# A change to a kernel

A Trainium2 kernel in raw Bass for eight cores. Each change is traced through the code before it is run; then its result is given, and at the end why.

## The inputs

From the reference program:

~~~python
kernel_name = 'mk_seq_postln_d1_jaxref_2048_bd54ba'
def setup_inputs(seed: int = 0):
    np.random.seed(seed)
    _w = jnp.asarray
    def _L0_attn_setup():
        import jax, jax.numpy as jnp
        import numpy as np
        B, T, D = (4, 2048, 2048)
        HS, NH, NG = (128, 16, 4)
        R = NH // NG
        key = jax.random.key(seed)
        ks = jax.random.split(key, 8)
        s = 0.02
        return {'x': jax.random.normal(ks[0], (B, T, D), dtype=jnp.float32), 'WQ': jax.random.normal(ks[1], (HS * NH, D), dtype=jnp.float32) * s, 'bQ': jax.random.normal(ks[2], (HS * NH,), dtype=jnp.float32) * s, 'WK': jax.random.normal(ks[3], (HS * NG, D), dtype=jnp.float32) * s, 'bK': jax.random.normal(ks[4], (HS * NG,), dtype=jnp.float32) * s, 'WV': jax.random.normal(ks[5], (HS * NG, D), dtype=jnp.float32) * s, 'bV': jax.random.normal(ks[6], (HS * NG,), dtype=jnp.float32) * s, 'proj': jax.random.normal(ks[7], (HS * NH, D), dtype=jnp.float32) * s}
    _L0_attn_in = _L0_attn_setup()
    def _L0_ffn_setup():
        import jax, jax.numpy as jnp
        import numpy as np
        HIDDEN = 2048
        INTER = 5632
        B, S = (2, 2048)
        def _ternary(key, shape):
            return jax.random.randint(key, shape, -1, 2).astype(jnp.float32)
        key = jax.random.key(seed)
        ks = jax.random.split(key, 7)
        x = jax.random.normal(ks[0], (B, S, HIDDEN), dtype=jnp.float32)
        gate_w = _ternary(ks[1], (INTER, HIDDEN))
        up_w = _ternary(ks[2], (INTER, HIDDEN))
        down_w = _ternary(ks[3], (HIDDEN, INTER))
        gate_s = jax.random.uniform(ks[4], (INTER,), minval=0.01, maxval=0.1, dtype=jnp.float32)
        up_s = jax.random.uniform(ks[5], (INTER,), minval=0.01, maxval=0.1, dtype=jnp.float32)
        down_s = jax.random.uniform(ks[6], (HIDDEN,), minval=0.01, maxval=0.1, dtype=jnp.float32)
        return {'x': x, 'gate_w': gate_w, 'up_w': up_w, 'down_w': down_w, 'gate_s': gate_s, 'up_s': up_s, 'down_s': down_s}
    _L0_ffn_in = _L0_ffn_setup()
    _d = {
        "L0_attn_x": _L0_attn_in["x"],
        "L0_attn_WQ": _L0_attn_in["WQ"],
        "L0_attn_bQ": _L0_attn_in["bQ"],
        "L0_attn_WK": _L0_attn_in["WK"],
        "L0_attn_bK": _L0_attn_in["bK"],
        "L0_attn_WV": _L0_attn_in["WV"],
        "L0_attn_bV": _L0_attn_in["bV"],
        "L0_attn_proj": _L0_attn_in["proj"],
        "L0_ffn_gate_w": _L0_ffn_in["gate_w"],
        "L0_ffn_up_w": _L0_ffn_in["up_w"],
        "L0_ffn_down_w": _L0_ffn_in["down_w"],
        "L0_ffn_gate_s": _L0_ffn_in["gate_s"],
        "L0_ffn_up_s": _L0_ffn_in["up_s"],
        "L0_ffn_down_s": _L0_ffn_in["down_s"],
    }
    _x0 = _d["L0_attn_x"]
    _d["L0_attn_x"] = jax.random.normal(jax.random.fold_in(jax.random.key(seed), 1), (2, 4096, 2048), dtype=_x0.dtype)
    del _x0
    return _d
~~~

## The kernel

This version passes the check below. Parts that the changes do not touch are left out, as marked.

~~~python
import math
import numpy as np
import ml_dtypes
import concourse.bass as bass
import concourse.mybir as mybir
from concourse.bass_utils import run_bass_kernel_spmd
F32 = mybir.dt.float32
BF16 = mybir.dt.bfloat16
AF = mybir.ActivationFunctionType
OP = mybir.AluOpType
AX = mybir.AxisListType
D = 2048
CT = 16
DQ = 512
T = 4096
NQ = 1024
NT = 8
IT = 44
EPS = 1e-5
RSQ = math.sqrt(128.0)
# ... lines 21 to 23 left out
class Prog:
    def __init__(self, nc):
# ... lines 26 to 29 left out
        self.own = {"tensor": "pe", "vector": "ve", "scalar": "se", "gpsimd": "ge"}
    def sem(self, name):
# ... lines 32 to 35 left out
    def op(self, eng, fn, waits=(), inc=True):
        name = self.sem(self.own[eng]) if inc else None
        self.q[eng].append((fn, [w for w in waits if w is not None], name, 1))
        if not inc:
            return None
        self.cnt[name] += 1
        return (name, self.cnt[name])
    def pe(self, fn, waits=(), inc=False):
        return self.op("tensor", fn, waits, inc)
    def ve(self, fn, waits=(), inc=True):
        return self.op("vector", fn, waits, inc)
    def se(self, fn, waits=(), inc=True):
        return self.op("scalar", fn, waits, inc)
    def dma(self, eng, fn, sem, waits=()):
        name = self.sem(sem)
        self.q[eng].append((fn, [w for w in waits if w is not None], name, 16))
        self.cnt[name] += 16
        return (name, self.cnt[name])
    def wait(self, eng, waits):
        self.q[eng].append((None, [w for w in waits if w is not None], None, 0))
    def emit(self):
        with self.nc.Block() as blk:
            for eng, items in self.q.items():
                def body(e, items=items):
                    seen = {}
                    for fn, waits, name, k in items:
                        for s, v in waits:
                            if seen.get(s, 0) < v:
                                e.wait_ge(self.sems[s], v)
                                seen[s] = v
                        if fn is not None:
                            ins = fn(e)
                            if name is not None:
                                ins.then_inc(self.sems[name], k)
                start = {"sync": blk.sync, "gpsimd": blk.gpsimd, "scalar": blk.scalar,
                                 "tensor": blk.tensor, "vector": blk.vector}[eng]
                start(body)
def build_program():
    nc = bass.Bass("TRN2", target_bir_lowering=False)
    def din(name, shape, dt=F32):
        return nc.dram_tensor(name, shape, dt, kind="ExternalInput").ap()
    xT = din("xT", [NT, 128, CT, 512])
    xq = din("xq", [NT, 128, D])
    wkd = din("wkd", [128, CT, DQ])
    wvd = din("wvd", [128, CT, DQ])
    wqd = din("wqd", [CT, 128, 4, DQ])
    prd = din("prd", [4, 4, 128, 4, 512])
    gud = din("gud", [IT, 128, 2, CT, 128])
    dnd = din("dnd", [4, 11, 128, 4, 512])
    bkd = din("bkd", [128, 4])
    bqd = din("bqd", [128, 4, 4])
    bqr = din("bqr", [4, DQ])
    bvr = din("bvr", [1, DQ])
    gsd = din("gsd", [128, IT])
    usd = din("usd", [128, IT])
    dsd = din("dsd", [1, D])
    mskd = din("mskd", [128, 512], BF16)
    idbd = din("idbd", [128, 128], BF16)
    outd = nc.dram_tensor("outd", [NQ, D], F32, kind="ExternalOutput").ap()
    x1fd = nc.dram_tensor("x1fd", [NQ, D], F32, kind="Internal").ap()
    out_r = outd.rearrange("(q p) o -> q p o", p=128)
    x1f_r = x1fd.rearrange("(q p) o -> q p o", p=128)
# ... lines 98 to 133 stand in the diff
        t = sb(name, shape, dt, o)
        o += -(-math.prod(shape) * size // 32) * 32 / KB
        return t
    gsc = small("gsc", [IT])
    usc = small("usc", [IT])
    bkc = small("bkc", [4])
    bqc = small("bqc", [4])
    bq16 = small("bq16", [4, 4])
    idb = small("idb", [128], BF16, 2)
    mx = small("mx", [2, 8])
    nmx = small("nmx", [NT])
    sm = small("sm", [NT, 2])
    rec = small("rec", [NT])
    st = small("st", [2, 4, 6])
    mv = small("mv", [2, 2])
    ve_ = small("vpe", [2])
    lnv = small("lnv", [2])
    rstd = small("rstd", [2])
    st2 = sb("st2", [NT, 4, 6], F32, 204)
    mv2 = sb("mv2", [NT, 2], F32, 205)
    lv2 = sb("lv2", [NT, 3], F32, 205.25)
    assert o <= 207.8
    bank = [nc.alloc_psum_tensor("pb%d" % i, [128, 512], F32) for i in range(8)]
# ... lines 157 to 419 stand in the diff
            tm = P.pe(lambda e, d=d: e.transpose(
# ... lines 421 to 552 stand in the diff
    t_out = []
    gate_end = [t_h[IT - 1][0], t_h[IT - 1][1]]
    def down(ch):
        nonlocal t_x1r
        t_ds[ch] = P.dma("sync", lambda e, ch=ch: e.dma_start(
            out=dsb[ch % 2][:], in_=dsd[:, ch * 512:(ch + 1) * 512].broadcast_to([128, 512])),
            "ds%d" % (ch % 2), att_end + [t_add[NT - 1]] if ch >= 2 else att_end)
        t_x1r = P.dma("sync", lambda e, ch=ch: e.dma_start(
            out=x1r[:], in_=x1f_c[:, :, ch * 512:(ch + 1) * 512]), "x1r",
            [t_st1[i] for i in range(NT)] + (gate_end if ch == 0 else [t_add[NT - 1]]))
# ... lines 563 to 569 stand in the diff
        for it in range(cut):
            s = ch * 11 + it // 4
            for tt in range(NT):
                hw = t_h[IT - 5] if it == 0 else (t_h[IT - 1] if it == IT - 4 else [])
                tm = mm(tt, it, [t_dT[s], bf[tt] if it == 0 else None, *hw], it % 4 == 3 and tt == NT - 1)
            if it % 4 == 3:
                t_dT_free[s] = tm
                if s + 8 < 44:
                    load_dT(s + 8, [tm])
        t_st = [None] * NT
        for tt in range(NT):
            for it in range(cut, IT):
                s = ch * 11 + it // 4
                hw = t_h[IT - 1] if it == IT - 4 else []
                tm = mm(tt, it, [t_dT[s], *hw] if it % 4 == 0 else (), it == IT - 1)
            t_st[tt] = bf[tt] = P.ve(lambda e, tt=tt: e.scalar_tensor_tensor(
                out=y2[:, tt, ch * 512:(ch + 1) * 512], in0=bank[tt][:], scalar=1.0,
                in1=dsb[ch % 2][:], op0=OP.mult, op1=OP.mult), [tm, t_ds[ch], *(gate_end if ch == 0 else ())])
            if ch == 3:
                ta = P.ve(lambda e, tt=tt: e.tensor_add(
                    y2[:, tt, ch * 512:(ch + 1) * 512], y2[:, tt, ch * 512:(ch + 1) * 512],
                    x1r[:, tt, :]), [t_st[tt], t_x1r])
                tb = P.ve(lambda e, tt=tt: e.bn_stats(
                    out=st2[:, tt, ch, :], in_=y2[:, tt, ch * 512:(ch + 1) * 512]), [ta])
                t1 = P.ve(lambda e, tt=tt: e.bn_aggr(
                    out=mv2[:, tt, :], in_=st2[:, tt].rearrange("p a s -> p (a s)")), [tb])
                t1 = P.ve(lambda e, tt=tt: e.tensor_scalar(
                    out=lv2[:, tt, 0:1], in0=mv2[:, tt, 1:2], scalar1=float(EPS), scalar2=None,
                    op0=OP.add), [t1])
                t1 = P.se(lambda e, tt=tt: e.activation(
                    out=lv2[:, tt, 1:2], in_=lv2[:, tt, 0:1], func=AF.Ln), [t1])
                t1 = P.se(lambda e, tt=tt: e.activation(
                    out=lv2[:, tt, 2:3], in_=lv2[:, tt, 1:2], func=AF.Exp, scale=-0.5), [t1])
                npart = 4 if tt == NT - 1 else 1
                w = D // npart
                for q in range(npart):
                    tn = P.ve(lambda e, tt=tt, q=q, w=w: e.tensor_scalar(
                        out=y2[:, tt, q * w:(q + 1) * w], in0=y2[:, tt, q * w:(q + 1) * w],
                        scalar1=mv2[:, tt, 0:1], scalar2=lv2[:, tt, 2:3],
                        op0=OP.subtract, op1=OP.mult), [t1])
                    t_out.append(P.dma("sync", lambda e, tt=tt, q=q, w=w: e.dma_start(
                        out=out_r[tt][:, q * w:(q + 1) * w], in_=y2[:, tt, q * w:(q + 1) * w]),
                        "out", [tn]))
        s0 = ch * 11 + cut // 4
        for s in range(s0, ch * 11 + 11):
            t_dT_free[s] = tm
            if s + 8 < 44:
                load_dT(s + 8, [tm])
        if ch < 3:
            for tt in range(NT):
                t_add[tt] = P.ve(lambda e, tt=tt: e.tensor_add(
                    y2[:, tt, ch * 512:(ch + 1) * 512], y2[:, tt, ch * 512:(ch + 1) * 512],
                    x1r[:, tt, :]), [t_st[tt], t_x1r])
                P.ve(lambda e, tt=tt: e.bn_stats(
                    out=st2[:, tt, ch, :], in_=y2[:, tt, ch * 512:(ch + 1) * 512]), [t_add[tt]])
    for ch in range(4):
        down(ch)
    P.wait("sync", [t_out[-1]])
# ... lines 628 to 632 left out
def kernel(L0_attn_x, L0_attn_WQ, L0_attn_bQ, L0_attn_WK, L0_attn_bK,
# ... lines 634 to 642 left out
    wkd = con(WK.reshape(DQ, CT, 128).transpose(2, 1, 0))
    wvd = con(WV.reshape(DQ, CT, 128).transpose(2, 1, 0))
    wqd = con(WQ.reshape(4, DQ, CT, 128).transpose(2, 3, 0, 1))
    prd = con(proj.reshape(4, 4, 128, 4, 512).transpose(1, 3, 2, 0, 4))
    g4 = arr(L0_ffn_gate_w).reshape(IT, 128, CT, 128).transpose(0, 3, 2, 1)
    u4 = arr(L0_ffn_up_w).reshape(IT, 128, CT, 128).transpose(0, 3, 2, 1)
    gud = con(np.stack([g4, u4], axis=2))
    dnd = con(arr(L0_ffn_down_w).reshape(4, 512, 11, 4, 128).transpose(0, 2, 4, 3, 1))
    bQ = arr(L0_attn_bQ)
    shared = dict(
        wkd=wkd, wvd=wvd, wqd=wqd, prd=prd, gud=gud, dnd=dnd,
        bkd=con(arr(L0_attn_bK).reshape(4, 128).T),
        bqd=con(bQ.reshape(4, 4, 128).transpose(2, 1, 0)),
        bqr=con(bQ.reshape(4, DQ)),
        bvr=con(arr(L0_attn_bV).reshape(1, DQ)),
        gsd=con(arr(L0_ffn_gate_s).reshape(IT, 128).T),
        usd=con(arr(L0_ffn_up_s).reshape(IT, 128).T),
        dsd=con(arr(L0_ffn_down_s).reshape(1, D)),
        idbd=np.eye(128, dtype=f32).astype(ml_dtypes.bfloat16))
    in_maps = []
    for c in range(8):
# ... lines 664 to 666 left out
        xb = x[b].reshape(NT, 4, 128, D)[:, tiles].reshape(NT, 512, CT, 128)
# ... lines 668 to 671 left out
        in_maps.append(dict(shared, xT=xTc, xq=con(x[b][own].reshape(NT, 128, D)), mskd=con(m)))
# ... lines 673 to 679 left out
~~~

## The check

Each version is built for the chip and then run in the instruction-level simulator with its race detector on. The run must end, and the outputs must be finite and agree with the reference within bounds. A version can fail by a data race, a semaphore race, a deadlock, NaN or inf, wrong values, a read of memory that it has not written, or a refusal by the build. The simulator fills memory that was never written with NaN and refuses most reads of bytes that still belong to an earlier tile. The race detector takes semaphore waits and drains, with what follows from them, as order. Queue order serves between TensorE's matmuls and transposes, except in the row-tile case below; on another engine it does not order a compute instruction's write after an earlier compute instruction's read, whatever the distance. It also counts as data races, when nothing orders them, two engines on one PSUM bank and 32-partition quadrant, reads included; two matmuls from different row tiles of one tiling mode into one bank and quadrant; and two Pool instructions in which different Q7 cores both read or both write the same 16 partitions, the cores being counted from each operand's start partition. A wait on an engine's compute instruction covers its earlier compute instructions. Most reads of SBUF or PSUM bytes last written under another tensor's name are refused, padding included.

## Change 1, to the kernel above

~~~diff
--- before.py
+++ after.py
@@ -98,36 +98,40 @@
     x1f_c = x1fd.rearrange("(q p) o -> p q o", p=128)
     def sb(name, shape, dt, kb):
         return nc.alloc_sbuf_tensor_at(name, [128] + shape, dt, offset=BASE + int(kb * KB))
-    kT = [sb("kTl", [4, 4, 512], BF16, 152), sb("kTh", [4, 4, 512], BF16, 32)]
-    vv = [sb("vvl", [16, 512], BF16, 168), sb("vvh", [16, 512], BF16, 48)]
-    xown = sb("xown", [CT, 512], BF16, 0)
-    stg = [sb("stg0", [4, 512], F32, 16), sb("stg1", [4, 512], F32, 24)]
-    wk = sb("wk", [CT, DQ], BF16, 64)
-    wv = sb("wv", [CT, DQ], BF16, 80)
-    wqs = sb("wqs", [CT, DQ], BF16, 96)
-    xch = [sb("xch0", [CT, 512], BF16, 112), sb("xch1", [CT, 512], BF16, 128)]
+    KV = [80, 88, 96, 104, 112, 120, 24, 16]
+    kT = [sb("kT%d" % j, [4, 512], BF16, KV[j]) for j in range(NT)]
+    vv = [sb("vv%d" % j, [4, 512], BF16, KV[j] + 4) for j in range(NT)]
+    wk = sb("wk", [CT, DQ], BF16, 0)
+    wv = sb("wv", [CT, DQ], BF16, 64)
+    wqs = sb("wqs", [CT, DQ], BF16, 152)
+    xown = sb("xown", [CT, 512], BF16, 16)
+    xown4 = sb("xown4", [CT, 128], BF16, 192)
+    xch = [sb("xch0", [CT, 512], BF16, 32), sb("xch1", [CT, 512], BF16, 48)]
+    stg = [sb("stg%d" % i, [4, 512], F32, 168 + 8 * i) for i in range(3)]
+    pjs = sb("pjs", [4, D], BF16, 128)
     qT = sb("qT", [4, NQ], BF16, 144)
-    pjs = sb("pjs", [4, D], BF16, 184)
-    NSC = [7, 8]
-    sc = [sb("sc0", [7, 512], F32, 64), sb("sc1", [8, 512], F32, 78)]
-    x1b = [sb("x1b0", [D], BF16, 96), sb("x1b1", [D], BF16, 100)]
-    pt = [sb("pt%d" % i, [4, 128], BF16, 104 + i) for i in range(4)]
-    zn = sb("zn", [512], BF16, 108)
-    zT = [sb("zT0", [4, 128], BF16, 110), sb("zT1", [4, 128], BF16, 111)]
-    pp = [sb("pp0", [7, 512], BF16, 112), sb("pp1", [8, 512], BF16, 119)]
-    y1 = [sb("y10", [D], F32, 128), sb("y11", [D], F32, 136)]
-    x1T = sb("x1T", [CT, NQ], BF16, 0)
+    qn = [sb("qn0", [DQ], BF16, 205), sb("qn1", [DQ], BF16, 196)]
+    LSC = [sb("lsc0", [4, 512], F32, 32), sb("lsc1", [3, 512], F32, 40)]
+    LPP = [sb("lpp0", [4, 512], BF16, 184), sb("lpp1", [3, 512], BF16, 188)]
+    LZN = sb("lzn", [512], BF16, 46)
+    USC = sb("usc_", [8, 512], F32, 152)
+    UPP = sb("upp", [8, 512], BF16, 184)
+    UZN = sb("uzn", [512], BF16, 78)
+    x1b = sb("x1b", [D], BF16, 74)
+    y1 = [sb("y10", [D], F32, 168), sb("y11", [D], F32, 176)]
+    pt = [sb("pt%d" % i, [4, 128], BF16, 192 + i) for i in range(4)]
+    zT = [sb("zT%d" % i, [4, 128], BF16, 196 + i) for i in range(4)]
+    x1T = [sb("x1T0", [CT, 512], BF16, 0), sb("x1T1", [CT, 512], BF16, 16)]
     gu = [sb("gu%d" % i, [2, CT, 128], BF16, 32 + 8 * i) for i in range(4)]
-    hT = sb("hT", [IT, NQ], BF16, 64)
+    hT = [sb("hT0", [IT, 512], BF16, 64), sb("hT1", [IT, 512], BF16, 108)]
     dT = [sb("dT%d" % i, [4, 512], BF16, 152 + 4 * i) for i in range(8)]
-    sil = [sb("sil%d" % i, [512], F32, 184 + 2 * i) for i in range(4)]
+    sil = [sb("sil%d" % i, [512], F32, 200 + 2 * i) for i in range(2)]
     y2 = sb("y2", [NT, D], F32, 0)
     x1r = sb("x1r", [NT, 512], F32, 184)
     dsb = [sb("dsb0", [512], F32, 200), sb("dsb1", [512], F32, 202)]
     bvb = sb("bvb", [DQ], F32, 200)
     bqb = sb("bqb", [DQ], F32, 202)
     msk = sb("msk", [512], BF16, 204)
-    qn = sb("qn", [DQ], BF16, 205)
     o = 206.0
     def small(name, shape, dt=F32, size=4):
         nonlocal o
@@ -157,263 +161,290 @@
     bankb = [b[:].bitcast(BF16) for b in bank]
     P = Prog(nc)
     bf = [None] * 8
+    t_wk, t_wv = [None] * CT, [None] * CT
+    t_x = [[None] * CT for _ in range(NT)]
+    def load_piece(dst, src, lo, hi, sem, table, waits=()):
+        tk = P.dma("gpsimd", lambda e: e.dma_start(out=dst[:, lo:hi, :], in_=src[:, lo:hi, :]),
+                   sem, waits)
+        for ct in range(lo, hi):
+            table[ct] = tk
+    def load_x(j, waits):
+        for p in range(4):
+            load_piece(xch[j % 2], xT[j], 4 * p, 4 * p + 4, "x%d_%d" % (j % 2, p), t_x[j],
+                       waits if p == 0 else ())
+    cuts0 = [0, 1, 2, 4, 6, 8, 10, 12, 14, 16]
+    for p, (lo, hi) in enumerate(zip(cuts0, cuts0[1:])):
+        load_piece(wk, wkd, lo, hi, "wk%d" % p, t_wk)
+        load_piece(xch[0], xT[0], lo, hi, "xa%d" % p, t_x[0])
+        load_piece(wv, wvd, lo, hi, "wv%d" % p, t_wv)
+    load_x(1, [t_x[0][10]])
     t_c = {}
-    for nm, dst, src in (("bkc", bkc[:], bkd), ("bq16", bq16[:], bqd), ("idb", idb[:], idbd),
-                         ("msk", msk[:], mskd), ("gsc", gsc[:], gsd), ("usc", usc[:], usd),
-                         ("bvb", bvb[:], bvr.broadcast_to([128, DQ])),
-                         ("bqr", stg[0][:], bqr.unsqueeze(0).broadcast_to([128, 4, DQ]))):
-        t_c[nm] = P.dma("sync", lambda e, dst=dst, src=src: e.dma_start(out=dst, in_=src), "c_" + nm)
-    t = P.ve(lambda e: e.tensor_reduce(bqc[:], bq16[:], axis=AX.X, op=OP.add), [t_c["bq16"]])
-    t_bqc = t
-    t = P.ve(lambda e: e.tensor_add(stg[0][:, 0:2, :], stg[0][:, 0:2, :], stg[0][:, 2:4, :]),
-             [t_c["bqr"]])
-    t_bqb = P.ve(lambda e: e.tensor_add(bqb[:], stg[0][:, 0, :], stg[0][:, 1, :]), [t])
-    NP = [8] + [4] * 7
-    t_wk, t_wv = [], []
-    t_x = [[None] * CT for _ in range(NT)]
-    def load_x(j, p, waits):
-        n = CT // NP[j]
-        tk = P.dma("gpsimd", lambda e: e.dma_start(
-            out=xch[j % 2][:, p * n:(p + 1) * n, :], in_=xT[j][:, p * n:(p + 1) * n, :]),
-            "x%d_%d" % (j % 2, p), waits)
-        for ct in range(p * n, (p + 1) * n):
-            t_x[j][ct] = tk
-    for p in range(8):
-        s = slice(2 * p, 2 * p + 2)
-        t_wk.append(P.dma("gpsimd", lambda e, s=s: e.dma_start(out=wk[:, s, :], in_=wkd[:, s, :]),
-                          "wk%d" % p))
-        load_x(0, p, ())
-        t_wv.append(P.dma("gpsimd", lambda e, s=s: e.dma_start(out=wv[:, s, :], in_=wvd[:, s, :]),
-                          "wv%d" % p))
-    for p in range(4):
-        load_x(1, p, ())
-    t_stg = [None, t_bqb]
-    t_stg = [t_bqb, None]
-    t_wq, t_pj = [], []
-    nfold = 0
-    def fold(src, dst, gate):
-        nonlocal nfold
-        b = nfold % 2
-        nfold += 1
+    def const(nm, dst, src, waits=()):
+        t_c[nm] = P.dma("sync", lambda e: e.dma_start(out=dst, in_=src), "c_" + nm, waits)
+    const("bkc", bkc[:], bkd)
+    const("bq16", bq16[:], bqd, [t_x[0][4]])
+    for nm, dst, src in (("idb", idb[:], idbd), ("msk", msk[:], mskd), ("gsc", gsc[:], gsd),
+                         ("usc", usc[:], usd), ("bvb", bvb[:], bvr.broadcast_to([128, DQ]))):
+        const(nm, dst, src)
+    const("bqr", stg[0][:], bqr.unsqueeze(0).broadcast_to([128, 4, DQ]), [t_x[1][15]])
+    t_bqc = P.ve(lambda e: e.tensor_reduce(bqc[:], bq16[:], axis=AX.X, op=OP.add), [t_c["bq16"]])
+    t_stg = [None, None, None]
+    t_wq, t_pj = [None] * CT, [None] * 16
+    fold_q = []
+    def stage(src, table, i, dst, b, gate=None):
         tl = P.dma("sync", lambda e: e.dma_start(out=stg[b][:], in_=src), "stg%d" % b,
                    [t_stg[b], gate])
+        fold_q.append((b, tl, table, i, dst))
+    def fold():
+        b, tl, table, i, dst = fold_q.pop(0)
         t1 = P.ve(lambda e: e.tensor_add(stg[b][:, 0:2, :], stg[b][:, 0:2, :], stg[b][:, 2:4, :]),
                   [tl])
-        t2 = P.ve(lambda e: e.tensor_add(dst, stg[b][:, 0, :], stg[b][:, 1, :]), [t1])
-        t_stg[b] = t2
-        return t2
-    def fold_wq(n, gate):
+        t_stg[b] = table[i] = P.ve(
+            lambda e: e.tensor_add(dst, stg[b][:, 0, :], stg[b][:, 1, :]), [t1])
+    n_wq = n_pj = 0
+    def stage_wq(gate=None):
+        nonlocal n_wq
+        i = n_wq
+        n_wq += 1
+        stage(wqd[i], t_wq, i, wqs[:, i, :], (i + 1) % 3, gate)
+    def stage_pj():
+        nonlocal n_pj
+        i = n_pj
+        n_pj += 1
+        g, c = i // 4, i % 4
+        stage(prd[g, c], t_pj, i, pjs[:, g, c * 512:(c + 1) * 512], i % 2)
+    def folds_wq(n):
         for _ in range(n):
-            dt = len(t_wq)
-            t_wq.append(fold(wqd[dt], wqs[:, dt, :], gate))
-    def fold_pj(n):
+            fold()
+            if n_wq < CT:
+                stage_wq()
+    def folds_pj(n):
         for _ in range(n):
-            i = len(t_pj)
-            g, c = i // 4, i % 4
-            t_pj.append(fold(prd[g, c], pjs[:, g, c * 512:(c + 1) * 512], None))
+            fold()
+            if n_pj < 16:
+                stage_pj()
     t_kT = [[None] * 4 for _ in range(NT)]
     t_vv = [None] * 32
-    t_own = [None] * 4
+    t_own = [None] * 5
     t_qT = [None] * NT
     t_kv = [None] * NT
-    def evac_k(j, dq, tm):
-        t_kT[j][dq] = bf[dq] = P.se(lambda e: e.activation(
-            out=kT[j // 4][:, j % 4, dq, :], in_=bank[dq][:], func=AF.Identity,
+    def evac_k(j, dq, bk, tm):
+        t_kT[j][dq] = bf[bk] = P.se(lambda e: e.activation(
+            out=kT[j][:, dq, :], in_=bank[bk][:], func=AF.Identity,
             bias=bkc[:, dq:dq + 1]), [tm, t_c["bkc"]])
-    def evac_v(j, sv, tm):
-        t_vv[j * 4 + sv] = bf[4 + sv] = P.ve(lambda e: e.tensor_add(
-            vv[j // 4][:, (j % 4) * 4 + sv, :], bank[4 + sv][:], bvb[:]), [tm, t_c["bvb"]])
-    def mm_k(j, dq, ct, waits, inc):
+    def evac_v(j, sv, bk, tm):
+        t_vv[j * 4 + sv] = bf[bk] = P.ve(lambda e: e.tensor_add(
+            vv[j][:, sv, :], bank[bk][:], bvb[:]), [tm, t_c["bvb"]])
+    def mm_k(j, dq, ct, bk, waits, inc):
         return P.pe(lambda e: e.matmul(
-            bank[dq][:], wk[:, ct, dq * 128:(dq + 1) * 128], xch[j % 2][:, ct, :],
+            bank[bk][:], wk[:, ct, dq * 128:(dq + 1) * 128], xch[j % 2][:, ct, :],
             start=(ct == 0), stop=(ct == CT - 1)), waits, inc)
-    def mm_v(j, sv, ct, waits, inc):
+    def mm_v(j, sv, ct, bk, waits, inc):
         return P.pe(lambda e: e.matmul(
-            bank[4 + sv][:], xch[j % 2][:, ct, sv * 128:(sv + 1) * 128], wv[:, ct, :],
+            bank[bk][:], xch[j % 2][:, ct, sv * 128:(sv + 1) * 128], wv[:, ct, :],
             start=(ct == 0), stop=(ct == CT - 1)), waits, inc)
+    def k_group(j, dq, bk):
+        for ct in range(CT):
+            tm = mm_k(j, dq, ct, bk, [t_x[j][ct], bf[bk] if ct == 0 else None], ct == CT - 1)
+        evac_k(j, dq, bk, tm)
+    def v_group(j, sv, bk):
+        for ct in range(CT):
+            tm = mm_v(j, sv, ct, bk, [t_wv[ct], bf[bk] if ct == 0 else None], ct == CT - 1)
+        evac_v(j, sv, bk, tm)
+        t_kv[j] = tm
+    def k_outer(j):
+        for ct in range(CT):
+            for dq in range(4):
+                tm = mm_k(j, dq, ct, dq, [t_x[j][ct], bf[dq] if ct == 0 else None], ct == CT - 1)
+                if ct == CT - 1:
+                    evac_k(j, dq, dq, tm)
     def own_copy(j):
-        t_own[j] = P.ve(lambda e: e.tensor_copy(
-            xown[:, :, j * 128:(j + 1) * 128], xch[j % 2][:, :, 0:128]),
-            [t_x[j][ct] for ct in range(CT)])
+        dst = xown[:, :, j * 128:(j + 1) * 128] if j < 4 else xown4[:]
+        t_own[j] = P.ve(lambda e: e.tensor_copy(dst, xch[j % 2][:, :, 0:128]),
+                        [t_x[j][ct] for ct in range(CT)])
     def kv_first():
         for ct in range(CT):
             last = ct == CT - 1
             for dq in range(4):
-                tm = mm_k(0, dq, ct, [t_wk[ct // 2], t_x[0][ct]], last)
+                tm = mm_k(0, dq, ct, dq, [t_wk[ct], t_x[0][ct]], last)
                 if last:
-                    evac_k(0, dq, tm)
+                    evac_k(0, dq, dq, tm)
             for sv in range(4):
-                tm = mm_v(0, sv, ct, [t_wv[ct // 2]], last)
+                tm = mm_v(0, sv, ct, 4 + sv, [t_wv[ct]], last)
                 if last:
-                    evac_v(0, sv, tm)
+                    evac_v(0, sv, 4 + sv, tm)
         t_kv[0] = tm
         own_copy(0)
-    def kv(j, after_first=None):
-        for dq in range(4):
-            for ct in range(CT):
-                tm = mm_k(j, dq, ct, [t_x[j][ct], bf[dq] if ct == 0 else None], ct == CT - 1)
-            evac_k(j, dq, tm)
-            if dq == 0 and after_first is not None:
-                after_first()
-        for s in range(4):
-            for ct in range(CT):
-                tm = mm_v(j, s, ct, [bf[4 + s]] if ct == 0 else (), ct == CT - 1)
-            evac_v(j, s, tm)
-        t_kv[j] = tm
-        if j < 4:
-            own_copy(j)
     def q_batch():
-        for dq in range(4):
-            for ct in range(CT):
+        for ct in range(CT):
+            for dq in range(4):
                 tm = P.pe(lambda e, ct=ct, dq=dq: e.matmul(
                     bank[dq][:], wqs[:, ct, dq * 128:(dq + 1) * 128], xown[:, ct, :],
                     start=(ct == 0), stop=(ct == CT - 1)),
-                    [t_wq[CT - 1], t_own[3], bf[dq]] if ct == 0 else (), ct == CT - 1)
-            tq = bf[dq] = P.se(lambda e, dq=dq: e.activation(
-                out=qT[:, dq, 0:512], in_=bank[dq][:], func=AF.Identity,
-                bias=bqc[:, dq:dq + 1]), [tm, t_bqc])
-        for i in range(4):
-            t_qT[i] = tq
-    t_qn = None
-    def q_tile(i):
-        nonlocal t_qn
+                    [t_wq[ct], t_own[3], bf[dq]] if ct == 0 else [t_wq[ct]], ct == CT - 1)
+                if ct == CT - 1:
+                    t_qT[0] = bf[dq] = P.se(lambda e, dq=dq: e.activation(
+                        out=qT[:, dq, 0:512], in_=bank[dq][:], func=AF.Identity,
+                        bias=bqc[:, dq:dq + 1]), [tm, t_bqc])
+        for i in range(1, 4):
+            t_qT[i] = t_qT[0]
+    t_qn = [None] * NT
+    t_bqb = None
+    def q_tile(i, bk):
+        src = xown4[:] if i == 4 else xch[i % 2][:, :, 0:128]
         for ct in range(CT):
             tm = P.pe(lambda e, ct=ct: e.matmul(
-                bank[4][:], xch[i % 2][:, ct, 0:128], wqs[:, ct, :],
+                bank[bk][:], src[:, ct, :], wqs[:, ct, :],
                 start=(ct == 0), stop=(ct == CT - 1)),
-                [bf[4], t_wq[CT - 1]] if ct == 0 else (), ct == CT - 1)
-        t_kv[i] = tm
-        t_qn = bf[4] = P.ve(lambda e: e.tensor_add(qn[:], bank[4][:], bqb[:]),
-                            [tm, t_bqb, t_qT[i - 1]])
-    def q_turn(i):
+                [bf[bk], t_wq[CT - 1], t_own[4]] if ct == 0 else (), ct == CT - 1)
+        if i > 4:
+            t_kv[i] = tm
+        t_qn[i] = bf[bk] = P.ve(lambda e: e.tensor_add(qn[i % 2][:], bank[bk][:], bqb[:]),
+                                [tm, t_bqb, t_qT[i - 2]])
+    def q_turn(i, bk):
         for dq in range(4):
             tm = P.pe(lambda e, dq=dq: e.transpose(
-                bankb[5][:, dq * 128:(dq + 1) * 128], qn[:, dq * 128:(dq + 1) * 128], idb[:]),
-                [bf[5], t_qn, t_c["idb"]] if dq == 0 else (), dq == 3)
-        t_qT[i] = bf[5] = P.se(lambda e: e.activation(
+                bankb[bk][:, dq * 128:(dq + 1) * 128], qn[i % 2][:, dq * 128:(dq + 1) * 128],
+                idb[:]), [bf[bk], t_qn[i], t_c["idb"]] if dq == 0 else (), dq == 3)
+        t_qT[i] = bf[bk] = P.se(lambda e: e.activation(
             out=qT[:, :, i * 128:(i + 1) * 128],
-            in_=bankb[5][:, 0:512].rearrange("p (d t) -> p d t", d=4), func=AF.Copy), [tm])
+            in_=bankb[bk][:, 0:512].rearrange("p (d t) -> p d t", d=4), func=AF.Copy), [tm])
     kv_first()
-    fold_wq(2, t_kv[0])
-    for j in range(1, NT):
-        if j + 1 < NT:
-            for p in range(4):
-                load_x(j + 1, p, [t_kv[j - 1], t_own[j - 1] if j - 1 < 4 else None])
-        kv(j, (lambda j=j: q_turn(j - 1)) if j >= 5 else None)
+    stage_wq(t_x[1][15])
+    stage_wq()
+    for j in range(1, 7):
+        load_x(j + 1, [t_kv[j - 1], t_own[j - 1] if j - 1 <= 4 else None])
+        if j == 1:
+            k_outer(j)
+        else:
+            for dq in range(4):
+                k_group(j, dq, dq)
+                if j == 6 and dq == 0:
+                    q_turn(5, 6)
+                    q_turn(4, 7)
+        for sv in range(4):
+            v_group(j, sv, 4 + sv)
+        if j <= 4:
+            own_copy(j)
+        if j == 1:
+            t = P.ve(lambda e: e.tensor_add(stg[0][:, 0:2, :], stg[0][:, 0:2, :], stg[0][:, 2:4, :]),
+                     [t_c["bqr"]])
+            t_bqb = t_stg[0] = P.ve(
+                lambda e: e.tensor_add(bqb[:], stg[0][:, 0, :], stg[0][:, 1, :]), [t])
+            stage_wq()
+        if j < 5:
+            folds_wq([0, 3, 4, 4, 5][j])
         if j == 4:
+            stage_pj()
+            stage_pj()
+        if j == 5:
             q_batch()
-        if j >= 4:
-            q_tile(j)
-        if j <= 3:
-            fold_wq([0, 4, 5, 5][j], t_kv[0])
-        else:
-            fold_pj(4)
-    order = [6, 7, 5, 4, 3, 2, 1, 0]
-    S_BANKS, T_BANKS, Z_BANK, PJ_BANKS = [0, 1, 2], [3, 4], 5, [6, 7]
+            q_tile(5, 4)
+            q_tile(4, 5)
+            folds_pj(4)
+        if j == 6:
+            folds_pj(4)
+    order = [3, 2, 1, 0, 7, 6, 5, 4]
+    place = {i: m for m, i in enumerate(order)}
+    S_BANKS, T_BANKS, Z_BANK, PJ_BANKS = [2, 3], [4, 5], 6, [7, 6]
     ns = nt = npj = npt = 0
-    t_sc = [None, None]
-    t_pp = [None, None]
+    t_sc = {}
+    t_pp = {}
+    t_zn_free = None
     t_pt = [None] * 4
-    t_zT = [None, None]
+    t_zT = [None] * 4
+    t_zTr = [None] * NT
     t_exp = [None] * NT
-    t_rec = [None] * NT
+    t_z = [None] * NT
     t_zn = [None] * NT
     t_x1b = [None] * NT
-    t_xb_free = [None, None]
+    t_xb_free = None
     t_st1 = [None] * NT
     t_xq = [None] * NT
     t_x1T = [None] * NT
-    t_z = [None] * NT
-    t_zn_free = None
     t_stat = [None] * NT
-    def load_xq(k):
-        i = order[k]
-        t_xq[i] = P.dma("sync", lambda e: e.dma_start(out=y1[k % 2][:], in_=xq[i]), "xq%d" % (k % 2),
-                        [t_kv[NT - 1], t_st1[order[k - 2]] if k >= 2 else None])
-    def pos(k, c):
-        return NSC[k % 2] - 1 - c
-    def scores(k):
+    t_norm = [None] * NT
+    t_n = [None] * NT
+    def sc_of(i):
+        return (USC, "u") if i > 3 else (LSC[(3 - i) % 2], (3 - i) % 2)
+    def pp_of(i):
+        return (UPP, "u") if i > 3 else (LPP[(3 - i) % 2], (3 - i) % 2)
+    def load_xq(m):
+        i = order[m]
+        t_xq[i] = P.dma("sync", lambda e: e.dma_start(out=y1[m % 2][:], in_=xq[i]), "xq%d" % (m % 2),
+                        [t_st1[order[m - 2]], t_x1b[order[m - 2]]] if m >= 2 else t_stg[0:2])
+    def scores(i):
         nonlocal ns
-        i, b = order[k], k % 2
-        tv = None
+        b = place[i] % 2
+        buf, key = sc_of(i)
         for c in range(i, -1, -1):
-            bk = S_BANKS[ns % 3]
+            bk = S_BANKS[ns % 2]
             ns += 1
             for dq in range(4):
                 tm = P.pe(lambda e, c=c, dq=dq, bk=bk: e.matmul(
-                    bank[bk][:], qT[:, dq, i * 128:(i + 1) * 128], kT[c // 4][:, c % 4, dq, :],
+                    bank[bk][:], qT[:, dq, i * 128:(i + 1) * 128], kT[c][:, dq, :],
                     start=(dq == 0), stop=(dq == 3 and c < i)),
                     [bf[bk], t_qT[i], t_kT[c][3]] if dq == 0 else (), dq == 3 and c < i)
             if c == i:
                 tm = P.pe(lambda e, bk=bk: e.matmul(
                     bank[bk][:], idb[:], msk[:], start=False, stop=True), [t_c["msk"], t_c["idb"]], True)
-            p = pos(k, c)
-            tv = P.ve(lambda e, c=c, p=p, bk=bk: e.tensor_scalar(
-                out=sc[b][:, p, :], in0=bank[bk][:], scalar1=1.0, scalar2=None,
-                op0=OP.mult, op1=OP.max, accum_out=mx[:, b, c:c + 1]), [tm, t_sc[b]])
-            bf[bk] = tv
-        return P.ve(lambda e: e.tensor_reduce(
+            tv = bf[bk] = P.ve(lambda e, c=c, bk=bk: e.tensor_scalar(
+                out=buf[:, i - c, :], in0=bank[bk][:], scalar1=1.0, scalar2=None,
+                op0=OP.mult, op1=OP.max, accum_out=mx[:, b, c:c + 1]), [tm, t_sc.get(key)])
+        tn = P.ve(lambda e: e.tensor_reduce(
             nmx[:, i:i + 1], mx[:, b, 0:i + 1], axis=AX.X, op=OP.max, negate=True), [tv])
-    def softmax(k, t_nm):
-        i, b = order[k], k % 2
-        p0, n = pos(k, i), i + 1
-        cuts = [(p0, p0 + (n + 1) // 2, 0), (p0 + (n + 1) // 2, p0 + n, 1)] if n > 2 else [(p0, p0 + n, 0)]
+        pb, pkey = pp_of(i)
+        n = i + 1
+        cuts = [(0, (n + 1) // 2, 0), ((n + 1) // 2, n, 1)] if n > 2 else [(0, n, 0)]
         te = []
         for lo, hi, h in cuts:
             te.append(P.se(lambda e, lo=lo, hi=hi, h=h: e.activation(
-                out=pp[b][:, lo:hi, :], in_=sc[b][:, lo:hi, :], func=AF.Exp,
-                bias=nmx[:, i:i + 1], scale=1.0, accum_out=sm[:, i, h:h + 1]), [t_nm, t_pp[b]]))
-        t_sc[b] = te[-1]
-        t_exp[i] = [te[0] if p < cuts[0][1] else te[-1] for p in range(NSC[b])]
-        if n > 2:
-            t1 = P.ve(lambda e: e.tensor_scalar(
-                out=rec[:, i:i + 1], in0=sm[:, i, 0:1], scalar1=sm[:, i, 1:2], scalar2=RSQ,
-                op0=OP.add, op1=OP.mult), [te[-1]])
-        else:
-            t1 = P.ve(lambda e: e.tensor_scalar(
-                out=rec[:, i:i + 1], in0=sm[:, i, 0:1], scalar1=RSQ, scalar2=None,
-                op0=OP.mult), [te[-1]])
-        t_rec[i] = P.ve(lambda e: e.reciprocal(rec[:, i:i + 1], rec[:, i:i + 1]), [t1])
-    def turn_p(k, c):
+                out=pb[:, lo:hi, :], in_=buf[:, lo:hi, :], func=AF.Exp,
+                bias=nmx[:, i:i + 1], scale=1.0, accum_out=sm[:, i, h:h + 1]), [tn, t_pp.get(pkey)]))
+        t_sc[key] = te[-1]
+        t_exp[i] = [te[0] if p < cuts[0][1] else te[-1] for p in range(n)]
+    def turn_p(i, c):
         nonlocal nt, npt
-        i, b, p = order[k], k % 2, pos(k, c)
+        pb, pkey = pp_of(i)
         bk = T_BANKS[nt % 2]
         nt += 1
         r = npt % 4
         npt += 1
         for j in range(4):
             tm = P.pe(lambda e, j=j: e.transpose(
-                bankb[bk][:, j * 128:(j + 1) * 128], pp[b][:, p, j * 128:(j + 1) * 128], idb[:]),
-                [bf[bk], t_exp[i][p]] if j == 0 else (), j == 3)
-        t_pp[b] = tm
+                bankb[bk][:, j * 128:(j + 1) * 128], pb[:, i - c, j * 128:(j + 1) * 128], idb[:]),
+                [bf[bk], t_exp[i][i - c]] if j == 0 else (), j == 3)
+        t_pp[pkey] = tm
         tv = bf[bk] = P.se(lambda e: e.activation(
             out=pt[r][:].rearrange("p j t -> p (j t)"), in_=bankb[bk][:, 0:512], func=AF.Copy),
             [tm, t_pt[r]])
         return r, tv
-    def values(k):
-        nonlocal t_zn_free
-        i = order[k]
+    def values(i, hooks=None):
+        hooks = hooks or {}
         cs = list(range(i, -1, -1))
         ready = {}
         for m in range(len(cs) + 2):
             if m < len(cs):
-                ready[m] = turn_p(k, cs[m])
+                ready[m] = turn_p(i, cs[m])
             if m >= 2:
                 c = cs[m - 2]
                 r, tv = ready[m - 2]
                 for j in range(4):
                     first, last = m == 2 and j == 0, m == len(cs) + 1 and j == 3
                     tm = P.pe(lambda e, c=c, r=r, j=j, first=first, last=last: e.matmul(
-                        bank[Z_BANK][:], pt[r][:, j, :], vv[c // 4][:, (c % 4) * 4 + j, :],
+                        bank[Z_BANK][:], pt[r][:, j, :], vv[c][:, j, :],
                         start=first, stop=last),
                         [tv, t_vv[c * 4 + 3], bf[Z_BANK] if first else None] if j == 0 else (), j == 3)
                 t_pt[r] = tm
+            if m in hooks:
+                hooks[m]()
         t_z[i] = tm
+        zn = UZN if i > 3 else LZN
         t_zn[i] = bf[Z_BANK] = P.ve(lambda e: e.tensor_copy(zn[:], bank[Z_BANK][:]),
                                     [tm, t_zn_free])
-    def project(k):
-        nonlocal nt, npj, t_zn_free
-        i, b = order[k], k % 2
+    def turn_z(i):
+        nonlocal nt, t_zn_free
+        zn = UZN if i > 3 else LZN
         bk = T_BANKS[nt % 2]
         nt += 1
         for d in range(4):
@@ -421,132 +452,213 @@
                 bankb[bk][:, d * 128:(d + 1) * 128], zn[:, d * 128:(d + 1) * 128], idb[:]),
                 [bf[bk], t_zn[i]] if d == 0 else (), d == 3)
         t_zn_free = tm
-        tz = bf[bk] = P.ve(lambda e: e.tensor_copy(
-            zT[b][:].rearrange("p d t -> p (d t)"), bankb[bk][:, 0:512]), [tm, t_zT[b]])
+        t_zTr[i] = bf[bk] = P.ve(lambda e: e.tensor_copy(
+            zT[i % 4][:].rearrange("p d t -> p (d t)"), bankb[bk][:, 0:512]), [tm, t_zT[i % 4]])
+    def project(i):
+        nonlocal npj
+        b = place[i] % 2
+        if i > 1:
+            t1 = P.ve(lambda e: e.tensor_scalar(
+                out=rec[:, i:i + 1], in0=sm[:, i, 0:1], scalar1=sm[:, i, 1:2], scalar2=RSQ,
+                op0=OP.add, op1=OP.mult), [t_exp[i][-1]])
+        else:
+            t1 = P.ve(lambda e: e.tensor_scalar(
+                out=rec[:, i:i + 1], in0=sm[:, i, 0:1], scalar1=RSQ, scalar2=None,
+                op0=OP.mult), [t_exp[i][-1]])
+        t_rec = P.ve(lambda e: e.reciprocal(rec[:, i:i + 1], rec[:, i:i + 1]), [t1])
         for c in range(4):
             pb = PJ_BANKS[npj % 2]
             npj += 1
             for d in range(4):
                 tm = P.pe(lambda e, c=c, d=d, pb=pb: e.matmul(
-                    bank[pb][:], zT[b][:, d, :], pjs[:, d, c * 512:(c + 1) * 512],
+                    bank[pb][:], zT[i % 4][:, d, :], pjs[:, d, c * 512:(c + 1) * 512],
                     start=(d == 0), stop=(d == 3)),
-                    [bf[pb], tz, t_pj[15]] if d == 0 else (), d == 3)
+                    [bf[pb], t_zTr[i], t_pj[15]] if d == 0 else (), d == 3)
             ty = bf[pb] = P.ve(lambda e, c=c, pb=pb: e.scalar_tensor_tensor(
                 out=y1[b][:, c * 512:(c + 1) * 512], in0=bank[pb][:], scalar=rec[:, i:i + 1],
                 in1=y1[b][:, c * 512:(c + 1) * 512], op0=OP.mult, op1=OP.add),
-                [tm, t_rec[i], t_xq[i]])
+                [tm, t_rec, t_xq[i]])
             ts = P.ve(lambda e, c=c: e.bn_stats(out=st[:, b, c, :], in_=y1[b][:, c * 512:(c + 1) * 512]),
                       [ty])
-        t_zT[b] = tm
-        t_stat[i] = ts
-    def norm1(k):
-        i, b = order[k], k % 2
-        ts = t_stat[i]
+        t_zT[i % 4] = tm
         t1 = P.ve(lambda e: e.bn_aggr(out=mv[:, b, :], in_=st[:, b].rearrange("p a s -> p (a s)")), [ts])
-        t1 = P.ve(lambda e: e.tensor_scalar(
+        t_stat[i] = P.ve(lambda e: e.tensor_scalar(
             out=ve_[:, b:b + 1], in0=mv[:, b, 1:2], scalar1=float(EPS), scalar2=None, op0=OP.add), [t1])
-        t1 = P.se(lambda e: e.activation(out=lnv[:, b:b + 1], in_=ve_[:, b:b + 1], func=AF.Ln), [t1])
+    def norm_a(i):
+        b = place[i] % 2
+        t1 = P.se(lambda e: e.activation(out=lnv[:, b:b + 1], in_=ve_[:, b:b + 1], func=AF.Ln), [t_stat[i]])
         t1 = P.se(lambda e: e.activation(out=rstd[:, b:b + 1], in_=lnv[:, b:b + 1], func=AF.Exp,
                                          scale=-0.5), [t1])
-        tn = P.ve(lambda e: e.tensor_scalar(
+        t_n[i] = P.ve(lambda e: e.tensor_scalar(
             out=y1[b][:], in0=y1[b][:], scalar1=mv[:, b, 0:1], scalar2=rstd[:, b:b + 1],
             op0=OP.subtract, op1=OP.mult), [t1])
-        t_x1b[i] = P.se(lambda e: e.activation(out=x1b[b][:], in_=y1[b][:], func=AF.Copy),
-                        [tn, t_xb_free[b]])
-        ts = P.dma("sync", lambda e: e.dma_start(out=x1f_r[i], in_=y1[b][:]), "x1f%d" % b, [tn])
-        t_st1[i] = ts
-        if k + 2 < NT:
-            P.wait("sync", [t_x1b[i]])
-            load_xq(k + 2)
-    def turn_x1(k):
-        nonlocal nt
-        i, b = order[k], k % 2
+        t_st1[i] = P.dma("sync", lambda e: e.dma_start(out=x1f_r[i], in_=y1[b][:]), "x1f%d" % b, [t_n[i]])
+    def norm_b(i):
+        m, b = place[i], place[i] % 2
+        t_x1b[i] = P.se(lambda e: e.activation(out=x1b[:], in_=y1[b][:], func=AF.Copy),
+                        [t_n[i], t_xb_free])
+        if m + 2 < NT:
+            load_xq(m + 2)
+    def turn_x1(i):
+        nonlocal nt, t_xb_free
         for h in range(2):
             bk = T_BANKS[nt % 2]
             nt += 1
             for d in range(8):
                 tm = P.pe(lambda e, d=d, h=h, bk=bk: e.transpose(
                     bankb[bk][:, d * 128:(d + 1) * 128],
-                    x1b[b][:, (h * 8 + d) * 128:(h * 8 + d + 1) * 128], idb[:]),
+                    x1b[:, (h * 8 + d) * 128:(h * 8 + d + 1) * 128], idb[:]),
                     [bf[bk], t_x1b[i]] if d == 0 else (), d == 7)
-            eng = P.se if h == 0 else P.ve
             src = bankb[bk].rearrange("p (d t) -> p d t", d=8)
-            dst = x1T[:, h * 8:h * 8 + 8, i * 128:(i + 1) * 128]
-            gate = t_pj[15] if h == 0 else None
+            dst = x1T[i // 4][:, h * 8:h * 8 + 8, (i % 4) * 128:(i % 4 + 1) * 128]
             if h == 0:
                 ta = bf[bk] = P.se(lambda e, dst=dst, src=src: e.activation(
-                    out=dst, in_=src, func=AF.Copy), [tm, t_pj[15]])
+                    out=dst, in_=src, func=AF.Copy), [tm])
             else:
                 tb = bf[bk] = P.ve(lambda e, dst=dst, src=src: e.tensor_copy(dst, src), [tm])
-        t_xb_free[b] = tm
+        t_xb_free = tm
         t_x1T[i] = [ta, tb]
-    t_gu = [None] * IT
+    t_gu = [[None, None] for _ in range(IT)]
     t_gu_free = [None] * 4
-    t_sil = [None] * 4
+    gu_at = {}
+    ngu = 0
+    t_sil = [None] * 2
     t_h = [[None, None] for _ in range(IT)]
     nu = 0
-    def load_gu(it, waits):
-        t_gu[it] = P.dma("gpsimd", lambda e: e.dma_start(out=gu[it % 4][:], in_=gud[it]),
-                         "gu%d" % (it % 4), list(waits) + [t_gu_free[it % 4]])
-    def unit(it, tch, gb, ub, more=()):
+    def load_gu(it, waits=()):
+        nonlocal ngu
+        s = ngu % 4
+        ngu += 1
+        gu_at[it] = (s, P.dma("gpsimd", lambda e: e.dma_start(out=gu[s][:], in_=gud[it]),
+                              "gu%d" % s, list(waits) + [t_gu_free[s]]))
+    def half(it, tch, w, bk, more=()):
+        s, tg = gu_at[it]
+        xw = [t for i in range(4 * tch, 4 * tch + 4) for t in t_x1T[i]]
+        for ct in range(CT):
+            tm = P.pe(lambda e, ct=ct: e.matmul(
+                bank[bk][:], gu[s][:, w, ct, :], x1T[tch][:, ct, :],
+                start=(ct == 0), stop=(ct == CT - 1)),
+                [tg, bf[bk]] + xw if ct == 0 else (), ct == CT - 1)
+        t_gu_free[s] = tm
+        return tm
+    def unit(it, tch, gb, ub, more=(), between=None):
         nonlocal nu
-        s = nu % 4
+        s = nu % 2
         nu += 1
-        xw = [w for i in range(4 * tch, 4 * tch + 4) for w in t_x1T[i]]
-        for w, bk in ((0, gb), (1, ub)):
-            for ct in range(CT):
-                tm = P.pe(lambda e, w=w, bk=bk, ct=ct: e.matmul(
-                    bank[bk][:], gu[it % 4][:, w, ct, :], x1T[:, ct, tch * 512:(tch + 1) * 512],
-                    start=(ct == 0), stop=(ct == CT - 1)),
-                    [t_gu[it], bf[bk]] + xw if ct == 0 else (), ct == CT - 1)
-            if w == 0:
-                ta = bf[gb] = P.se(lambda e: e.activation(
-                    out=sil[s][:], in_=bank[gb][:], func=AF.Silu, scale=gsc[:, it:it + 1]),
-                    [tm, t_sil[s], t_c["gsc"], *more])
-        t_gu_free[it % 4] = tm
+        tm = half(it, tch, 0, gb)
+        ta = bf[gb] = P.se(lambda e: e.activation(
+            out=sil[s][:], in_=bank[gb][:], func=AF.Silu, scale=gsc[:, it:it + 1]),
+            [tm, t_sil[s], t_c["gsc"], *more])
+        if between is not None:
+            between()
+        tm = half(it, tch, 1, ub)
         t_h[it][tch] = bf[ub] = t_sil[s] = P.ve(lambda e: e.scalar_tensor_tensor(
-            out=hT[:, it, tch * 512:(tch + 1) * 512], in0=bank[ub][:], scalar=usc[:, it:it + 1],
+            out=hT[tch][:, it, :], in0=bank[ub][:], scalar=usc[:, it:it + 1],
             in1=sil[s][:], op0=OP.mult, op1=OP.mult), [tm, ta, t_c["usc"], *more])
-    q_turn(7)
+    q_tile(6, 7)
+    k_group(7, 0, 0)
+    folds_pj(1)
+    q_turn(6, 5)
+    scores(3)
+    k_group(7, 1, 1)
+    folds_pj(1)
+    k_group(7, 2, 0)
+    values(3)
+    folds_pj(1)
+    scores(2)
+    turn_z(3)
+    k_group(7, 3, 1)
+    folds_pj(1)
+    q_tile(7, 7)
+    values(2)
+    scores(1)
+    turn_z(2)
+    q_turn(7, 5)
+    v_group(7, 0, 0)
+    folds_pj(1)
+    values(1)
+    scores(0)
+    turn_z(1)
+    v_group(7, 1, 1)
+    folds_pj(1)
+    v_group(7, 2, 0)
+    folds_pj(1)
+    values(0)
+    v_group(7, 3, 1)
+    folds_pj(1)
+    turn_z(0)
     load_xq(0)
     load_xq(1)
-    t_nm = {}
-    for k in range(NT + 3):
-        if k < NT:
-            t_nm[k] = scores(k)
-        if 2 <= k < NT + 2:
-            project(k - 2)
-        if 1 <= k < NT + 1:
-            values(k - 1)
-        if k < NT:
-            softmax(k, t_nm[k])
-        if 2 <= k < NT + 2:
-            norm1(k - 2)
-        if 3 <= k:
-            turn_x1(k - 3)
-        if k == 4:
-            for it in range(4):
-                load_gu(it, [t_z[4]])
-    att_end = [w for i in range(NT) for w in t_x1T[i]] + [t_st1[order[-1]], t_st1[order[-2]]]
+    FIRST = 6
+    for it in range(4):
+        load_gu(it, [t_z[0], t_zn_free, t_kv[7]] if it == 0 else ())
+    u_more = [t_vv[31], t_qn[7]]
+    scores(7)
+    project(3)
+    values(7, {4: lambda: norm_a(3), 7: lambda: norm_b(3)})
+    project(2)
+    scores(6)
+    turn_x1(3)
+    turn_z(7)
+    values(6, {3: lambda: norm_a(2), 6: lambda: norm_b(2)})
+    project(1)
+    scores(5)
+    turn_x1(2)
+    turn_z(6)
+    values(5, {3: lambda: norm_a(1), 5: lambda: norm_b(1)})
+    project(0)
+    scores(4)
+    turn_x1(1)
+    turn_z(5)
+    values(4, {3: lambda: norm_a(0), 5: lambda: norm_b(0)})
+    project(7)
+    turn_x1(0)
+    turn_z(4)
+    unit(0, 0, 0, 1, u_more, lambda: (norm_a(7), norm_b(7)))
+    load_gu(4)
+    project(6)
+    unit(1, 0, 0, 1, u_more, lambda: (norm_a(6),))
+    load_gu(5)
+    turn_x1(7)
+    norm_b(6)
+    project(5)
+    unit(2, 0, 0, 1, u_more, lambda: (norm_a(5),))
+    turn_x1(6)
+    norm_b(5)
+    project(4)
+    unit(3, 0, 0, 1, u_more, lambda: (norm_a(4),))
+    turn_x1(5)
+    norm_b(4)
+    unit(4, 0, 0, 1, u_more)
+    unit(5, 0, 0, 1, u_more)
+    turn_x1(4)
+    att_end = [w for i in range(NT) for w in t_x1T[i]] + [t_st1[4], t_st1[5]]
     ring = [0, 1, 2, 3, 4, 5, 6, 7]
     nr = 0
-    seq = [(it, 1) for it in range(4)] + [(it, 0) for it in range(4)]
-    seq += [(it, h) for it in range(4, IT) for h in (1, 0)]
+    seq = [(2, 1), (3, 1), (4, 1), (5, 1)]
+    again = [0, 1]
+    for it in range(FIRST, IT):
+        seq += [(it, 1), (it, 0)]
+        if it in (12, 20):
+            seq.append(((it - 12) // 8, 1))
+    loads = [s[0] for n, s in enumerate(seq) if n >= 4 and s[1] == 1]
     t_dT = [None] * 44
     t_dT_free = [None] * 44
     def load_dT(s, waits):
         t_dT[s] = P.dma("gpsimd", lambda e: e.dma_start(out=dT[s % 8][:], in_=dnd[s // 11, s % 11]),
                         "dT%d" % (s % 8), waits)
-    first = True
+    left = {}
     for it, h in seq:
-        unit(it, h, ring[nr % 8], ring[(nr + 1) % 8], att_end if first else ())
-        first = False
+        left[it] = left.get(it, 0) + 1
+    for n, (it, h) in enumerate(seq):
+        unit(it, h, ring[nr % 8], ring[(nr + 1) % 8], att_end if n == 0 else ())
         nr += 2
-        if h == 0 and it + 4 < IT:
-            load_gu(it + 4, ())
+        left[it] -= 1
+        if left[it] == 0 and loads:
+            load_gu(loads.pop(0))
         if (it, h) == (16, 0):
             for s in range(8):
-                load_dT(s, [t_z[0]])
+                load_dT(s, att_end)
     t_ds = [None] * 4
     t_add = [None] * NT
     t_x1r = None
@@ -563,7 +675,7 @@
         def mm(tt, it, waits, inc):
             s = ch * 11 + it // 4
             return P.pe(lambda e: e.matmul(
-                bank[tt][:], hT[:, it, tt * 128:(tt + 1) * 128], dT[s % 8][:, it % 4, :],
+                bank[tt][:], hT[tt // 4][:, it, (tt % 4) * 128:(tt % 4 + 1) * 128], dT[s % 8][:, it % 4, :],
                 start=(it == 0), stop=(it == IT - 1)), waits, inc)
         cut = 40 if ch < 3 else 12
         tm = None
~~~

### Trace

1. Diff in order.
 - SBUF map: `kT`/`vv` become eight 4+4 KiB pairs. `wk` 0, `wv` 64, `wqs` 152, `xch` 32/48, `stg` x3 at 168-192. `sil` goes from four at 184-192 to two at 200-204. `x1T` and `hT` split in halves.
 - Loads: `load_piece`, `xa*` semaphores; `load_x` puts its waits on piece 0 only; constants, staging and folds are re-queued.
 - K/V: `k_group`, `v_group`, `k_outer`; `xown4` and two `qn` buffers.
 - Attention: order 3,2,1,0,7,6,5,4; banks S 2/3, T 4/5, Z 6, PJ 7/6; separate lower and upper buffers.
 - Gate/up: `half`, `unit`, `load_gu` with rotating slots; six units run inside attention; new `seq`; `load_dT` gated by `att_end`.
 - Down: `hT[tt // 4]` indexing. The `dsb` and `x1r` loads are not in the diff.

2. Load pieces. In `load_x`, only p=0 waits. The Pool queue blocks in `wait_ge`, so pieces 1 to 3 are issued afterwards. For j=2 the wait is t_kv[0] and t_own[0]. For j=7 it is t_kv[5], which `q_tile(5, 4)` has moved past its own read of `xch[1]`. Semaphore `x1_p` is reused by j=3 behind t_kv[1], whose matmuls waited for every piece of j=1. That closes both the overwrite and the shared semaphore.

3. Staging. `wqd` piece i uses stg (i+1)%3: pieces 0,1,2 go to 1,2,0, and piece 2 is queued after `t_bqb = t_stg[0]`. Fold counts are 3+4+4+5 = 16 for wq and 4+4+8 = 16 for pj. `load_xq(0)` and `load_xq(1)` write 168-184, which are stg0/stg1, and wait `t_stg[0:2]`. stg2 (184-192) is reused by `LPP`; its exps wait a VectorE reduce issued after the folds. No gap.

4. Does `kT6` (24-28) overwrite `xown` (16-32) too early? Its evacuation waits PE groups of j=6, queued after `q_batch`. `kT7` comes later still. `LSC` (32-46) overlays `xch0`: its last reader `q_tile(6, 7)` precedes `scores(3)` on PE, and the VectorE write waits the scores' tm. `USC` over `wqs`: `q_tile(7, 7)` precedes `scores(7)`. `zT0` at 196 over `qn1`: `q_turn(7, 5)` precedes `turn_z(0)`. All follow from PE completions that the writers wait on.

5. Transposed x1. `x1T1` (16-32) overlays pairs 6 and 7; `turn_x1(7)` follows `values(7)` and `values(6)` on PE. `x1T0` over `wk`: `turn_x1(3)` follows `k_group(7, 3, 1)`. `x1b` (74-78) and `UZN` (78-79) over `wv`: their first writes follow `v_group(7, 3, 1)` through PE waits. The x1b reuse carries `t_xb_free`.

6. PSUM. Bank 6 is Z and also PJ, but both go through `bf[6]`. S uses 2/3 while K/V of chunk 7 uses 0/1, again with `bf`. `q_turn(7, 5)` shares T bank 5 via `bf`. Two engines never meet there unordered.

7. gu slots. Its 0 to 3 take slots 0 to 3, 4 takes 0 and 5 takes 1. In `seq`, (2,1) frees slot 2 and loads 6 there; (3,1) gives 7 to slot 3; (4,1) gives 8 to 0; (5,1) gives 9 to 1; (6,0) gives 10 to 2. `loads` runs 6..12, 0, 13..20, 1, 21..43, the order of use, so slot and freed item agree to the end. The first load waits `t_z[0], t_zn_free, t_kv[7]`, covering LSC, LZN and both xch. No cycle: each load waits only on work already queued on PE.

8. hT. Units 0 to 5 write 64-70, the old `wv`; `u_more` has `t_vv[31]`, whose evacuation waits the last V group. `hT1` starts at 110 with (2,1), behind `att_end`. `dT` 152-184 overlays USC and y1; its `att_end` includes t_st1[4] and t_st1[5]. Closed.

9. `sil` now at 200-204. The earlier owners are `bvb` (200-202) and `bqb` (202-204); `u_more` covers their last readers. The later owner is `dsb0` at 200-202 and `dsb1` at 202-204. Does the dsb load wait for the last gate unit? The unchanged line in `down` says `"ds%d" % (ch % 2), att_end + [t_add[NT - 1]] if ch >= 2 else att_end`. For ch=0 the waits are `att_end` only: t_x1T of all tiles and t_st1[4], t_st1[5]. None names a seq unit.

10. Does the sync queue hold it back another way? Printed sync items before it are constants, stages, `load_xq` and the x1f stores, all attention work. The first sync item waiting `gate_end` is the ch=0 `x1r` load, which comes after the dsb0 load. That protects dsb1 at ch=1, not dsb0. So the DMA into 200-202 starts once attention ends.

11. Who uses those bytes then? `s = nu % 2` with six units done: seq n=0 has s=0, so ScalarE writes `sil[0]` (200-202) and VectorE reads it in the `hT` product. The same slot repeats at every second unit through the 82 units of `seq` (6 + 82 = 88 = 2 x 44). Unit n=0 waits `att_end` too, but not `t_ds[0]`; the DMA and those ScalarE writes hang off one common event with nothing between. With the old map sil lay at 184-192, where the `x1r` load's `gate_end` guarded it.

12. What appears first? The DMA write of dsb0 and the first ScalarE write of sil0 after `att_end` are unordered on every schedule. Later, `down(0)` would read dsb0 over bytes last written as sil0, a refused read, and values would be wrong. These come tens of units later than the unordered pair.

13. Remaining place: `hT[tt // 4][:, it, (tt % 4) * 128...]` gives tt=5 half 1, columns 128-256, matching unit's tch. Fine.

14. Weighing: no build or deadlock fault was found in the printed lines. The dsb0 load against sil0 is certain and is met at the start of the main gate/up phase. The forecast is a data race in SBUF at 200-202 KiB; the stale read of dsb0 ranks second.

Verdict before the run: it fails with a data race (chance of passing: 4 in 100).

### Result

The version failed with a data race.

~~~text
RaceCondition: Single-core race (core 0)
WRITE(sil0_108) without proper synchronization with prior op WRITE(dsb0_112) that updates ds0 to 16, but this WRITE only waited on ds0 >= 0. The prior op is SDMA packets on HWDGE queue of SP (qSPDynamicHW) engines 0,1,2,3,4,5,6,7,8,9,10,11,12,13,14,15 (#56 on engine 0).
Prior Instruction I-252 :  SP DMACopy out=[dt.float32@dsb0_112_set:[[512, 128], [1, 512]]] in=[dt.float32@dsd_set:[[0, 128], [1, 512]]] queue=qSPDynamicHW mode=Copy oob_is_err=True cce_op=AluOpType.bypass single_packet=False ant_dge_precooked=True  update:S[ds0]+=16
Current Instruction I-794 : ACT Activation out=[dt.float32@sil0_108_set:[[512, 128], [1, 512]]] in=[dt.float32@pb0_set:[[512, 128], [1, 512]], 0, dt.float32@gsc_117_set+2:[[44, 128], [1, 1]], 0] func=ActivationFunctionType.Silu  update:S[se]++1
~~~

## Trying a fix

Steps 9 to 12 found this. The earlier write, I-252, is the ch=0 DMA into `dsb0` that raises ds0 to 16; the current one, I-794, is the `Silu` into `sil0` at ds0 >= 0. The `dsb` load has to wait for `gate_end`.

~~~diff
--- before.py
+++ after.py
@@ -669,5 +669,5 @@
         t_ds[ch] = P.dma("sync", lambda e, ch=ch: e.dma_start(
             out=dsb[ch % 2][:], in_=dsd[:, ch * 512:(ch + 1) * 512].broadcast_to([128, 512])),
-            "ds%d" % (ch % 2), att_end + [t_add[NT - 1]] if ch >= 2 else att_end)
+            "ds%d" % (ch % 2), att_end + [t_add[NT - 1]] if ch >= 2 else att_end + gate_end)
         t_x1r = P.dma("sync", lambda e, ch=ch: e.dma_start(
             out=x1r[:], in_=x1f_c[:, :, ch * 512:(ch + 1) * 512]), "x1r",
~~~

`gate_end` names the last VectorE products of `seq`, which cover every read of `sil` and, through their waits, every ScalarE write. Both `dsb` buffers are then loaded after `sil` is dead. No cycle arises: the sync items behind the load are not needed by gate/up, and the next one, `x1r`, already waits `gate_end`. The remaining risk is a second fault in the rest of gate/up or in `down`; the slot rotation and the overlays of `dT`, `y2` and `hT` recount cleanly. Chance of passing: 90 in 100.

The patched version passed the check.

The run confirms the missing wait; the patched version was not run on a chip. The patch cures the fault. `att_end` beside `gate_end` is redundant, since the gate units already waited for it. At ch=1 the added wait also changes nothing, because the `x1r` load queued before it holds for `gate_end`. What is given up is the overlap of the first `dsb0` load with the main gate/up units.

## Why change 1 failed

The rule that decides the case is that a DMA's write and an engine's write to the same bytes need an order that follows from semaphore waits or drains. The Trainium skill's overview page says that engines synchronize only through semaphores. Before the change `sil` lay under `x1r`, whose load waits `gate_end`, and `dsb0` shared no bytes with it.

A chip would be harmed (not run): later Silu writes replace the scales that `down(0)` multiplies by.

The trace in hindsight. The forecast was right. Steps 9 to 11 decided it, and they hold.

The result settles the pair, the DMA into `dsb0` against a Silu into `sil0`. Step 12's second fault, `dsb0` read after `sil0` wrote its bytes, was not reached in the run; the patched version lacks it, because there the load follows the last `sil` use. Step 10 rests on printed sync items only.

To carry over. When a change moves a buffer onto bytes that a later phase's DMA load fills, check that the load's waits, or those ahead of it on its queue, reach the moved buffer's last use, even where the load's own lines are not in the diff.
